# A change to a kernel

A Trainium2 kernel in raw Bass. Each change is traced through the code before it is run; then its result is given, and at the end why.

## The inputs

From the reference program:

~~~python
kernel_name = 'mk_decoder_preln_d4_seqx_r8_8ab293'
~~~

The reference program's inputs, by name, type and shape:

~~~text
x: float32 [2, 512, 128]
ctx_768: float32 [2, 32, 96]
L0_attn_Wq: float32 [128, 128]
L0_attn_Wk: float32 [128, 128]
L0_attn_Wv: float32 [128, 128]
L0_attn_Wo: float32 [128, 128]
L0_attn_q_scale: float32 [16]
L0_attn_k_scale: float32 [16]
L0_xattn_Wq: float32 [128, 128]
L0_xattn_bq: float32 [128]
L0_xattn_Wk: float32 [96, 128]
L0_xattn_bk: float32 [128]
L0_xattn_Wv: float32 [96, 128]
L0_xattn_bv: float32 [128]
L0_xattn_Wo: float32 [128, 128]
L0_xattn_bo: float32 [128]
L0_ffn_W_router: float32 [128, 4]
L0_ffn_W1: float32 [4, 128, 512]
L0_ffn_b1: float32 [4, 512]
L0_ffn_Wo: float32 [512, 128]
L0_ffn_bo: float32 [128]
L0_ffn_ln_gamma: float32 [128]
L0_ffn_ln_beta: float32 [128]
L1_attn_Wq: float32 [128, 128]
L1_attn_bq: float32 [128]
L1_attn_Wk: float32 [128, 128]
L1_attn_bk: float32 [128]
L1_attn_Wv: float32 [128, 128]
L1_attn_bv: float32 [128]
L1_attn_Wo: float32 [128, 128]
L1_attn_norm_w: float32 [8]
L1_xattn_Wq: float32 [128, 512]
L1_xattn_Wk: float32 [96, 512]
L1_xattn_Wv: float32 [96, 512]
L1_xattn_Wo: float32 [512, 128]
L1_xattn_bo: float32 [128]
L1_ffn_router_w: float32 [128, 9]
L1_ffn_router_b: float32 [9]
L1_ffn_w1: float32 [8, 128, 512]
L1_ffn_w2: float32 [8, 512, 128]
L2_attn_mask: bool [256, 256]
L2_attn_Wq: float32 [128, 128]
L2_attn_Wk: float32 [128, 128]
L2_attn_Wv: float32 [128, 128]
L2_attn_Wout: float32 [128, 128]
L2_xattn_Wq: float32 [128, 128]
L2_xattn_Wk: float32 [128, 96]
L2_xattn_Wv: float32 [128, 96]
L2_xattn_Wo: float32 [128, 128]
L2_xattn_bo: float32 [128]
L2_ffn_w_gate: float32 [512, 128]
L2_ffn_w_up: float32 [512, 128]
L2_ffn_w_down: float32 [128, 512]
L3_attn_qw: float32 [128, 128]
L3_attn_kw: float32 [128, 128]
L3_attn_vw: float32 [128, 128]
L3_attn_ow: float32 [128, 128]
L3_xattn_Wq: float32 [128, 128]
L3_xattn_bq: float32 [128]
L3_xattn_Wk: float32 [96, 128]
L3_xattn_bk: float32 [128]
L3_xattn_Wv: float32 [96, 128]
L3_xattn_bv: float32 [128]
L3_xattn_Wo: float32 [128, 128]
L3_xattn_bo: float32 [128]
L3_ffn_router_w: float32 [16, 128]
L3_ffn_router_bias: float32 [16]
L3_ffn_bank_mag: float32 [16, 128, 256]
L3_ffn_bank_freq: float32 [16, 128, 256]
L3_ffn_bank_phase: float32 [16, 256]
L3_ffn_bank_down: float32 [16, 256, 128]
L3_ffn_norm_w: float32 [128]
~~~

## The kernel

This version passes the check below. Parts that the changes do not touch are left out, as marked.

~~~python
import concourse.bass as bass
from concourse import mybir
from contextlib import ExitStack
F32 = mybir.dt.float32
BF16 = mybir.dt.bfloat16
ACT = mybir.ActivationFunctionType
ALU = mybir.AluOpType
AXIS = mybir.AxisListType
P = 128
BATCH, SEQ, D = 2, 512, 128
TILES = BATCH * SEQ // P
TPB = SEQ // P
BANK = 512
LN_EPS = 1e-5
HEADS, DH = 16, 8
GH = 4
HG = HEADS // GH
GROUPS = BATCH * HG
SLOTS = 2 * GH
PARTS = 6
SHIFT = PARTS * DH
STACK = 64
NEG = -1e30
KEYS, CTX_D = 32, 96
MAGIC = 12582912.0
BIG_INDEX = 1000.0
def spread(ap, axis, n):
    ap = ap.unsqueeze(axis)
    shape = list(ap.shape)
    shape[axis] = n
    return ap.to_broadcast(shape)
class Signal:
    def __init__(self, handle):
        self.handle, self.base = handle, 0
    def at(self, n):
        return n + self.base
    def close(self, total):
        self.base += total
class Chain:
    def __init__(self, engine, signal):
        self.engine, self.paced, self.count = engine, signal, 0
# ... lines 42 to 44 left out
    def finish(self):
        self.engine.wait_ge(self.paced.handle, self.paced.at(self.count))
# ... lines 47 to 49 left out
class Core:
# ... lines 51 to 57 stand in the diff
        self.stats = self.sbuf("bn_stats", [P, TILES, 6], F32)
# ... lines 59 to 61 left out
        self.minus_half = self.sbuf("minus_half", [P, 1], F32)
        self.ones = self.sbuf("ones", [P, P], F32)
        self.psum = ctx.enter_context(nc.psum_tensor("psum", [P, 8, BANK], F32))
        self.bank = [self.psum[:, i, :] for i in range(8)]
    def sbuf(self, name, shape, dt):
        return self.ctx.enter_context(self.nc.sbuf_tensor(name, shape, dt))
    def sig(self, name):
        if name not in self.signals:
            self.signals[name] = Signal(self.ctx.enter_context(self.nc.semaphore(name)))
        return self.signals[name]
def norm_vector(core, dve):
# ... lines 73 to 75 left out
    for half in range(BATCH):
# ... lines 77 to 86 left out
    for half in range(BATCH):
        dve.wait_ge(rstd.handle, rstd.at(half + 1))
        for t in range(half * TPB, (half + 1) * TPB):
            dve.tensor_scalar(core.xn[:, t, :], x[:, t, :], mv[:, t, 0:1], core.rstd[:, t:t + 1],
                              ALU.subtract, ALU.mult).then_inc(xn.handle, 1)
def norm_gpsimd(core, pool):
    var_eps, rstd = core.sig("ln_var_eps"), core.sig("ln_rstd")
    for half in range(BATCH):
        part = slice(half * TPB, (half + 1) * TPB)
# ... lines 96 to 104 stand in the diff
        if t % TPB == TPB - 1:
            last.then_inc(xnT_ps.handle, 1)
def norm_scalar(core, act):
    xnT_ps, xnT = core.sig("ln_xnT_ps"), core.sig("ln_xnT")
    for half in range(BATCH):
        act.wait_ge(xnT_ps.handle, xnT_ps.at(half + 1))
        act.copy(core.xnT[:, half * SEQ:(half + 1) * SEQ], core.bank[half][:, :]).then_inc(xnT.handle, 1)
def norm_close(core):
    for name, total in (("ln_stats", TILES), ("ln_aggr", TILES), ("ln_var_eps", BATCH), ("ln_rstd", BATCH),
                        ("ln_xn", TILES), ("ln_xnT_ps", BATCH), ("ln_xnT", BATCH)):
# ... lines 115 to 117 left out
        self.name, self.kind, self.causal, self.scale = name, kind, causal, scale
# ... lines 119 to 121 left out
def self_attention_project(core, cfg, w, w_sem, qk, v):
    nc = core.nc
    sig = core.sig
    proj, evac, norm_in, norm_out = sig("sa_proj"), sig("sa_evac"), sig("sa_norm_in"), sig("sa_norm_out")
    chain = sig("dve_chain")
    xnT, squared, tabled = sig("ln_xnT"), sig("sa_squared"), sig("sa_tabled")
# ... lines 128 to 131 left out
        norm2 = sbuf("norm2", [P, GROUPS * TPB, SLOTS])
        norm1 = sbuf("norm1", [P, GROUPS * TPB, SLOTS])
# ... lines 134 to 161 left out
        def sum_squares(dve, link, b):
            if cfg.kind == "silu":
                link(dve.tensor_tensor(squares[:, of(b)], rows[:, of(b)], rows[:, of(b)], ALU.mult))
            else:
                dve.wait_ge(squared.handle, squared.at(b + 1))
            link(dve.tensor_reduce(factor[:, of(b), :], squares[:, of(b)], AXIS.X, ALU.add))
            if cfg.kind == "silu":
                last = dve.tensor_scalar(norm2[:, of(b), :], factor[:, of(b), :], 1e-34, None, ALU.max)
            else:
                last = dve.tensor_scalar(norm2[:, of(b), :], factor[:, of(b), :], 1.0 / DH, 2.0 ** -23,
                                         ALU.mult, ALU.add)
            last.then_inc(norm_in.handle, 1)
# ... lines 174 to 265 left out
    if cfg.kind in ("silu", "square"):
# ... lines 267 to 272 left out
def square_heads(core, cfg, qk, v, attn):
    nc, sig = core.nc, core.sig
    softmax = cfg.kind != "square"
    stack_k, stack_q, k_ps, q_ps = sig("sa_stack_k"), sig("sa_stack_q"), sig("sa_turned"), sig("sa_turned_first")
# ... lines 277 to 279 left out
    exp_done, masked, pv_done = sig("weights_exp"), sig("sa_masked"), sig("sa_pv")
# ... lines 281 to 285 left out
    U = 2 * TPB
# ... lines 287 to 294 left out
        stack = [sbuf(f"stack{i}", [P, TPB, SLOTS, STACK], BF16) for i in range(2)]
        parts = sbuf("parts", [P, 3, TPB, SLOTS, DH], BF16)
        rest = sbuf("rest", [P, TPB, SLOTS, DH])
# ... lines 298 to 300 left out
        kT = sbuf("kT", [P, 3, 2, 2, SEQ], BF16)
        qT = sbuf("qT", [P, 3, 2, SEQ], BF16)
# ... lines 303 to 340 left out
        def stack_keys(dve, p, parts, done):
            h, m, lo = parts[:, 0], parts[:, 1], parts[:, 2]
            for i, part in enumerate((h, h, h, m, m, lo)):
                dve.tensor_copy(stack[p][:, :, GH:SLOTS, i * DH:(i + 1) * DH], part[:, :, GH:SLOTS, :])\
                   .then_inc(done.handle, 1)
        def stack_queries(engine, p, parts, done):
            h, m, lo = parts[:, 0], parts[:, 1], parts[:, 2]
            if softmax:
                engine.memset(stack[p][:, :, 0:GH, SHIFT:SHIFT + 3], 0.0).then_inc(done.handle, 1)
            for i, part in enumerate((h, m, lo, h, m, h)):
                engine.tensor_copy(stack[p][:, :, 0:GH, i * DH:(i + 1) * DH], part[:, :, 0:GH, :])\
                      .then_inc(done.handle, 1)
        def take_v(pool, g, p):
            if not (isinstance(g, int) and g < 2):
                wait_alone(pool, pv_done, (g - 1) * TPB)
            pool.tensor_copy(v_now[p][:, :, :, 0:DH],
                             v[:, bass.ds(g, 1), :, :].rearrange("p o t (h d) -> p (o t) h d", d=DH))\
                .then_inc(v_ready.handle, 1)
        def make_stack(pool, g, p):
            steps = [(g - 1) * CHAINED]
            def link(instruction):
                instruction.then_inc(pool_chain.handle, 1)
                steps[0] += 1
                wait_alone(pool, pool_chain, steps[0])
# ... lines 365 to 399 left out
        def scores(pe, g, i, first=False):
# ... lines 401 to 495 left out
        def copy_keys(act, g):
            act.wait_ge(k_ps.handle, k_ps.at(g + 1))
            for half in range(2):
                rows = slice(half * STACK, (half + 1) * STACK)
                act.copy(kT[rows, bass.ds(g % 3, 1), half, :, :].rearrange("p o a s -> p (o a) s"),
                         transposed(7)[rows, :, :]).then_inc(k_ready.handle, 1)
        def copy_queries(act, g):
            act.wait_ge(q_ps.handle, q_ps.at(g + 1))
            act.copy(qT[:, bass.ds(g % 3, 1), :, :].rearrange("p o a s -> p (o a) s"), transposed(7))\
               .then_inc(q_ready.handle, 1)
# ... lines 506 to 666 left out
    for s, total in ((stack_k, LAST * PARTS), (stack_q, LAST * Q_READY), (first_k, PARTS), (first_q, Q_READY),
                     (k_ps, GROUPS), (q_ps, GROUPS),
                     (k_ready, 2 * GROUPS), (q_ready, GROUPS), (st_done, GROUPS * U), (exp_done, GROUPS * U),
                     (pv_done, GROUPS * TPB), (o_copied, GROUPS), (o_ps, GROUPS), (o_done, GROUPS),
                     (v_ready, GROUPS), (filled, 8), (zeroed, 6), (pool_chain, LAST * CHAINED)):
        s.close(total)
    if softmax:
        for s, total in ((s_done, GROUPS * S), (max_done, GROUPS * S), (shift, GROUPS), (q2_ps, GROUPS),
                         (q2_ready, GROUPS), (inv_done, GROUPS)):
            s.close(total)
# ... lines 677 to 689 stand in the diff
    laid_out = [sig(f"streamed{i}") for i in range(3)]
    ring_full, max_done, shift = sig("sa_ring"), sig("sa_max"), sig("sa_shift")
    q2_ready, st_done, stack_q = sig("sa_q2"), sig("scores_ps"), sig("sa_stack_q")
    exp_done, masked, pv_done = sig("weights_exp"), sig("sa_masked"), sig("sa_pv")
# ... lines 694 to 697 left out
    U = 2 * TPB
    S = 12 if cfg.causal else 16
# ... lines 700 to 706 stand in the diff
    SLOW = cfg.kind != "plain"
    E = GH
    stacks = nc.dram_tensor(f"{cfg.name}_stacks", (GROUPS // 2, 2, PARTS, 2, P // 4, SEQ), BF16).ap()
    PLACES = (((0, 3, 1), (3, 2, 1), (5, 1, 1)), ((1, 3, 2), (2, 2, 2), (0, 1, 1)))
    with ExitStack() as ctx:
        def sbuf(name, shape, dt=F32):
            return ctx.enter_context(nc.sbuf_tensor(f"{cfg.name}_{name}", shape, dt))
        scratch = sbuf("scratch", [P, TPB * 2 * P]) if SLOW else None
        norm2, norm1, factor = [sbuf(name, [P, TILES * 2 * HEADS]) if cfg.kind == "silu" else None
# ... lines 716 to 718 left out
        stack = [sbuf(f"stack{i}", [P, TPB, 2, 2, 2, STACK], BF16) for i in range(2)]
        key_stack = sbuf("key_stack", [P, TPB, 2, 2, 2, STACK], BF16)
        key_rest = [sbuf(f"key_rest{i}", [P, TPB, GH, DH]) for i in range(2)]
        rest = [sbuf(f"rest{i}", [P, TPB, GH, DH]) for i in range(2)]
        v_now = [sbuf(f"v_now{i}", [P, TPB, GH, 32]) for i in range(2)]
        kT, qT = core.kT, core.qT
# ... lines 725 to 730 left out
        def score_steps():
            steps = []
            for qt in range(TPB):
                width = (qt + 1) * P if cfg.causal else SEQ
# ... lines 735 to 737 left out
        def steps_at(g, u):
            if u <= 3:
                first, last = [AHEAD + n * (S - AHEAD) // 3 for n in (u - 1, u)]
                return [(g + 1, i) for i in range(first, last)] if g + 1 <= LAST else []
            first, last = [n * AHEAD // (U - 3) for n in (u - 4, u - 3)]
            return [(g + 2, i) for i in range(first, last)] if g + 2 <= LAST else []
        def ring_order():
            order = [("scores", 0, i) for i in range(S)] + [("k", 1, 0), ("q", 1, 0)]
            order += [("scores", 1, i) for i in range(BEFORE_Q2)] + [("q2", 0, 0)]
            order += [("scores", 1, i) for i in range(BEFORE_Q2, AHEAD)]
# ... lines 748 to 755 stand in the diff
                        order.append(("q2", g + 1, 0))
            return order + [("out", LAST, 0)]
        order = ring_order()
        place = {item: n for n, item in enumerate(order)}
        def ring_bank(item):
            return core.bank[RING[place[item] % 3]]
        def wait_emptied(pe, item):
            if place[item] < 3:
                return
            kind, g, i = order[place[item] - 3]
# ... lines 766 to 788 left out
        def two_bytes(bank):
            return bank[:, :].bitcast(BF16).rearrange("p (a s) -> p a s", a=2)
# ... lines 791 to 807 left out
        def few_of(b):
            return slice(b * TPB * 2 * HEADS, (b + 1) * TPB * 2 * HEADS)
# ... lines 810 to 812 left out
        def sum_squares(dve, link, b):
            dve.wait_ge(evac.handle, evac.at(2 * TPB * (b + 1)))
            squares = by_channel(scratch[:, :])
            total = factor[:, few_of(b)].rearrange("p (x e) -> p x e", e=E)
            link(dve.tensor_tensor(scratch[:, :], flat[:, of(b)], flat[:, of(b)], ALU.mult))
            for half in (DH // 2, DH // 4):
                link(dve.tensor_tensor(squares[:, :, 0:half, :], squares[:, :, 0:half, :],
                                       squares[:, :, half:2 * half, :], ALU.add))
            link(dve.tensor_tensor(total, squares[:, :, 0, :], squares[:, :, 1, :], ALU.add))
            dve.tensor_scalar(norm2[:, few_of(b)], factor[:, few_of(b)], 1e-34, None, ALU.max)\
               .then_inc(norm_in.handle, 1)
# ... lines 824 to 838 left out
        def rotate(dve, link, b, n):
            def pairs(a):
# ... lines 841 to 857 left out
        def finish_heads(dve, link, b, n):
            if cfg.kind == "silu":
                scale_heads(dve, link, b, n)
            elif cfg.kind == "rope":
# ... lines 862 to 892 stand in the diff
            high, mid, low = [stack[g // 2 % 2][:, :, g % 2, :, :, SHIFT + i].rearrange("p t a h -> p t (a h)")
                              for i in range(3)]
            link(pool.tensor_scalar(top, top, -1.0, None, ALU.mult))
            link(pool.tensor_copy(high, top))
            link(pool.tensor_tensor(left, top, high, ALU.subtract))
            link(pool.tensor_copy(mid, left))
            pool.tensor_tensor(low, left, mid, ALU.subtract).then_inc(shift.handle, 1)
        def take_v(pool, g):
            pool.wait_ge(evac.handle, evac.at(2 * TPB * (g // HG + 1)))
            if g >= 2:
                pool.wait_ge(pv_done.handle, pv_done.at((g - 1) * TPB))
            pool.tensor_copy(v_now[g % 2][:, :, :, 0:DH], v[:, g, :, :].rearrange("p t (h d) -> p t h d", d=DH))\
                .then_inc(v_ready.handle, 1)
# ... lines 906 to 911 left out
        def pool_group(pool, link, g):
            for u in range(1, U + 1):
# ... lines 914 to 917 left out
                if cfg.causal and u == U and g < LAST:
                    mask_weights(pool, g + 1, 0)
                if u == 2 and g < LAST:
# ... lines 921 to 931 stand in the diff
                          start=True, stop=True).then_inc(proj.handle, 1)
        def turn(pe, p):
            wait_ready(pe, p // 2)
            if p == 1:
                pe.wait_ge(evac.handle, evac.at(2 * (TPB + 1)))
            else:
                wait_emptied(pe, ("turn", p, 0))
            for t in range(TPB):
                last = pe.transpose(turned_bank(p)[:, t * P:(t + 1) * P], qk[:, p, t, :], core.ident)
            last.then_inc(turned.handle if p == 1 else ring_full.handle, 1)
        def transpose_stacks(pe, out, a, g, done):
# ... lines 943 to 945 left out
            last.then_inc(done.handle, 1)
        def first_T(pe):
# ... lines 948 to 961 stand in the diff
        def scores(pe, g, i):
            item = ("scores", g, i)
# ... lines 964 to 970 stand in the diff
                    pe.wait_ge(laid_out[g // 2 % 3].handle, laid_out[g // 2 % 3].at(LAYOUTS * 16))
            wait_emptied(pe, item)
            half = heads[0] % 2
            tile = dict(tile_position=(half * STACK, 0))
# ... lines 975 to 1020 left out
        def tensor_group(pe, g):
            for u in range(1, U + 1):
                if u < U:
                    scores_T(pe, g, u)
                elif g < LAST:
# ... lines 1026 to 1033 stand in the diff
                    output_T(pe, g - 1)
                if u == 6 and g < LAST:
# ... lines 1036 to 1038 left out
        def weights(act, g, u):
            kt, pair = divmod(u, 2)
            act.wait_ge(st_done.handle, st_done.at(g * U + u + 1))
# ... lines 1042 to 1045 left out
            act.activation(probs[(g * TPB + kt) % 3][:, 2 * pair:2 * pair + 2, q_from:SEQ],
                           core.psum[:, b0:b0 + 2, 0:SEQ - q_from], ACT.Exp, scale=cfg.scale)\
               .then_inc(exp_done.handle, 1)
        def evacuate(act):
            func = ACT.Silu if cfg.kind == "silu" else ACT.Copy
            for t in range(TILES):
                b, tb = divmod(t, TPB)
                act.wait_ge(proj.handle, proj.at(t + 1))
                ps = core.bank[2 + t % 4]
                act.activation(qk[:, 2 * b:2 * b + 2, tb, :], ps[:, 0:256].rearrange("p (a c) -> p a c", a=2), func)\
# ... lines 1056 to 1065 stand in the diff
            else:
                wait_filled(act, ("turn", p, 0))
            if p == 3:
                act.wait_ge(parts_out.handle, parts_out.at(16 * 6))
            act.copy(split[:, p % 2, 0, :], turned_bank(p)[:, :]).then_inc(high_done.handle, 1)
# ... lines 1071 to 1080 stand in the diff
        def copy_output(act, g):
            act.wait_ge(pv_done.handle, pv_done.at((g + 1) * TPB))
            act.copy(oT[:, :], core.bank[6][:, :]).then_inc(o_copied.handle, 1)
        def scalar_group(act, g):
            for u in range(1, U):
# ... lines 1086 to 1095 stand in the diff
                weights(act, g + 1, 0)
        def take_rest(dve, p):
            if p > 1:
                wait_filled(dve, ("turn", p, 0))
            dve.wait_ge(high_done.handle, high_done.at(p))
            dve.tensor_tensor(remains[p % 2][:, :], turned_bank(p)[:, :], split[:, p % 2, 0, :], ALU.subtract)\
               .then_inc(rest_done.handle, 1)
        def take_low(dve, p):
            dve.wait_ge(mid_done.handle, mid_done.at(p))
            dve.tensor_tensor(split[:, p % 2, 2, :], remains[p % 2][:, :], split[:, p % 2, 1, :], ALU.subtract)\
               .then_inc(low_done.handle, 1)
# ... lines 1107 to 1110 left out
        def maxima(dve, g, i):
            item = ("scores", g, i)
            qt, heads, width = score_steps()[i]
# ... lines 1114 to 1127 left out
        def vector_group(dve, link, g):
# ... lines 1129 to 1140 stand in the diff
            @block.sync
            def _(sp):
                for p in range(1, GROUPS // 2):
                    for n, made in enumerate((high_done, mid_done, low_done)):
                        sp.wait_ge(made.handle, made.at(p))
                        store_part(sp, p, n)
                    sp.wait_ge(parts_out.handle, parts_out.at(16 * 6 * p))
                    if p == 3:
                        sp.wait_ge(st_done.handle, st_done.at(2 * U))
                    lay_out(sp, p)
            @block.gpsimd
            def _(pool):
# ... lines 1153 to 1163 stand in the diff
                    pool.memset(a, value).then_inc(filled.handle, 1)
                for p in range(2):
                    pool.memset(v_now[p][:, :, :, DH:32], 0.0).then_inc(filled.handle, 1)
# ... lines 1167 to 1175 stand in the diff
                    mask_weights(pool, 0, 0)
                for g in range(GROUPS):
                    pool_group(pool, link, g)
# ... lines 1179 to 1186 stand in the diff
                    scores(pe, 0, i)
                second_T(pe)
                for i in range(BEFORE_Q2):
# ... lines 1190 to 1198 left out
            @block.scalar
# ... lines 1200 to 1208 stand in the diff
                for g in range(GROUPS):
# ... lines 1210 to 1212 left out
            def _(dve):
                norm_vector(core, dve)
# ... lines 1215 to 1228 stand in the diff
                        take_low(dve, 1)
# ... lines 1230 to 1232 left out
                for g in range(GROUPS):
                    vector_group(dve, link, g)
# ... lines 1235 to 1251 stand in the diff
        s.close(total)
    if cfg.causal:
        masked.close(GROUPS * U)
def self_attention_out(core, cfg, w, attn):
    nc, sig = core.nc, core.sig
    ps, attnT_ready, done, added = sig("out_turned"), sig("xa_o"), sig("out_ps"), sig("out_added")
    with nc.sbuf_tensor(f"{cfg.name}_attnT", [P, TILES * P], F32) as attnT, nc.Block() as block:
# ... lines 1259 to 1293 left out
def self_attention(core, cfg, w, w_sem):
    with core.nc.sbuf_tensor(f"{cfg.name}_qk", [P, GROUPS // cfg.side, TPB, cfg.side * SLOTS * DH], F32) as qk, \
            core.nc.sbuf_tensor(f"{cfg.name}_v", [P, GROUPS, TPB, GH * DH], F32) as v, \
            core.nc.sbuf_tensor(f"{cfg.name}_attn", [P, TILES * HG, GH * DH], F32) as attn:
# ... lines 1298 to 1311 left out
        at, self.cols = 0, {}
        for part, width in (("wq", self.inner), ("wo", self.inner), ("bo", D), ("bq", self.chunks),
                            ("bk", self.chunks), ("bv", self.inner)):
# ... lines 1315 to 1324 left out
def prepare_context(core, cfgs, w, w_sem, ctx_w, ctx_sem):
    nc, sig = core.nc, core.sig
# ... lines 1327 to 1329 left out
    at = BATCH * KEYS + BATCH * P
    wk, wv = {}, {}
    for cfg in cfgs:
# ... lines 1333 to 1336 left out
    for cfg in cfgs:
# ... lines 1338 to 1343 left out
    with nc.sbuf_tensor("cx_k_rows", [P, len(cfgs), 4, BATCH * KEYS], F32) as k_rows, \
            nc.sbuf_tensor("cx_v_rows", [P, len(cfgs), BATCH, BANK], F32) as v_rows, nc.Block() as block:
# ... lines 1346 to 1361 left out
        def _(act):
            act.wait_ge(v_done.handle, v_done.at(len(cfgs)))
            for n, cfg in enumerate(cfgs):
                for b in range(BATCH):
                    act.copy(v_rows[:, n, b, 0:cfg.inner], v_ps[cfg.name, b]).then_inc(v_copied.handle, 1)
        def mask_values(engine, n, b):
# ... lines 1368 to 1371 left out
            return engine.tensor_tensor(core.vbd[cfg.name][:, b, :, :], rows, mask, ALU.mult)
        def add_value_bias(engine, n, b):
            rows = v_rows[:, n, b, 0:cfgs[n].inner]
# ... lines 1375 to 1380 stand in the diff
                    if cfgs[n].biased:
                        pool.wait_ge(w_sem[cfgs[n].name], 16)
                        add_value_bias(pool, n, b).then_inc(v_biased.handle, 1)
                        pool.wait_ge(v_biased.handle, v_biased.at(biased.index(n) * BATCH + b + 1))
                    mask_values(pool, n, b).then_inc(v_made.handle, 1)
# ... lines 1386 to 1391 stand in the diff
                dve.wait_ge(w_sem[cfg.name], 16)
                for c in range(cfg.chunks):
                    src = k_ps[cfg.name][:, c * BATCH * KEYS:(c + 1) * BATCH * KEYS]
# ... lines 1395 to 1420 left out
    for s, total in ((v_copied, len(cfgs) * BATCH), (v_biased, len(biased) * BATCH), (v_made, len(on_gpsimd) * BATCH)):
        s.close(total)
    chain.close(count[0])
def cross_attention(core, cfg, w, w_sem):
    nc, sig = core.nc, core.sig
    H, C, PK = cfg.heads, cfg.chunks, cfg.prob_chunks
# ... lines 1427 to 1429 left out
    exp_done, inv_done, prob, pT_ps, pT_ready = (sig("weights_exp"), sig("weights_inv"), sig("xa_prob"), sig("xa_pT_ps"),
                                                 sig("xa_pT"))
    o_ps, o_ready, out_ps, out_read, chain = (sig("out_turned"), sig("xa_o"), sig("out_ps"), sig("out_added"),
                                              sig("dve_chain"))
    nan_in, nan_ps, replaced, xnT = sig("xa_nan_in"), sig("xa_nan_ps"), sig("xa_replaced"), sig("ln_xnT")
    kbd, vbd, cols = core.kbd[cfg.name], core.vbd[cfg.name], cfg.cols
    WIDTH = H * KEYS
# ... lines 1437 to 1441 left out
        qT = sbuf("qT", [P, C, TILES * P])
# ... lines 1443 to 1495 left out
        def project(pe, t):
            pe.wait_ge(o_ready.handle, o_ready.at(t + 1))
            if t >= 2:
                pe.wait_ge(out_read.handle, out_read.at(t - 1))
            for c in range(C):
                last = pe.matmul(core.bank[4 + t % 2][:, 0:D], oT[:, c, t * P:(t + 1) * P],
                                 w[:, cols["wo"]][:, c * D:(c + 1) * D], start=c == 0, stop=c == C - 1)
            last.then_inc(out_ps.handle, 1)
# ... lines 1504 to 1638 left out
    for s, total in ((q_ps, BATCH * C), (q_ready, BATCH * C), (s_ps, TILES), (minus_max, TILES), (inv_done, TILES), (top_done, TILES), (x_biased, 1),
                     (exp_done, TILES), (prob, TILES), (pT_ps, TILES), (pT_ready, TILES),
                     (o_ps, TILES), (o_ready, TILES), (out_ps, TILES), (out_read, TILES), (chain, count[0])):
        s.close(total)
    if cfg.guarded:
        for s, total in ((clip_done, TILES), (nan_in, 1), (nan_ps, 1), (replaced, BATCH)):
# ... lines 1645 to 1653 left out
def router_tensor(core, pe, router, n, done, bank=2):
    xnT = core.sig("ln_xnT")
# ... lines 1656 to 1665 left out
    nc, sig = core.nc, core.sig
# ... lines 1667 to 1790 left out
    for s, total in ((logits_ps, 1), (picked, 1), (masked, E), (mT_ps, E * BATCH), (mT_ready, E * BATCH),
                     (oT_ps, BATCH), (oT_ready, BATCH), (h_ps, C * BATCH), (h_ready, C * BATCH), (y_ps, BATCH),
                     (var_eps, 1), (rstd, 1), (chain, count[0])):
# ... lines 1794 to 1797 left out
    nc, sig = core.nc, core.sig
# ... lines 1799 to 1810 left out
        rest = sbuf("rest", [P, TILES, N])
# ... lines 1812 to 1816 left out
        def load(sp, e, p, later=False):
# ... lines 1818 to 1825 left out
        def up(pe, e, p, half_e, first=False):
# ... lines 1827 to 1834 left out
        def down(pe, e, p, half_e, first=False):
# ... lines 1836 to 1925 left out
    for s, total in ((logits_ps, 1), (exp_in, 1), (exp_out, 1), (w1_in[0], 16 * E // 2), (w1_in[1], 16 * E // 2),
                     (w2_in[0], 16 * E // 2), (w2_in[1], 16 * E // 2), (up_ps, E * C), (h_ready, E * C),
                     (y_ps, E * BATCH), (y_read, E * BATCH), (chain, count[0])):
# ... lines 1929 to 1932 left out
    nc, sig = core.nc, core.sig
# ... lines 1934 to 2087 left out
    for s, total in ((sums_in, 1), (x_gate_ready, 1), (sums_ps, 1), (wq_ready, 3), (xq_ready, TILES), (xT_ps, BATCH), (xT_ready, BATCH),
                     (gu_ps, TILES), (gate_ready, TILES), (gu_read, TILES), (hq_ready, TILES), (hT_ps, TILES),
                     (hT_ready, TILES), (y_ps, TILES), (scaled, TILES), (chain, count[0])):
# ... lines 2091 to 2099 left out
def routed_experts(core, w, w_sem, up_dram, down_dram, out):
    nc, sig = core.nc, core.sig
# ... lines 2102 to 2117 left out
    exp_done, ln_done, z_done, u_done, k_done, block_known = sig("ff_exp"), sig("ff_ln"), sig("ff_z"), sig("ff_u"), sig("ff_k"), sig("ff_block_known")
# ... lines 2119 to 2150 left out
        before = sbuf("before", [P, N])
# ... lines 2152 to 2162 left out
        second = sbuf("second", [P, B])
# ... lines 2164 to 2556 left out
                count[0] = link.count
# ... lines 2558 to 2570 stand in the diff
        layout, n_consts = constants_layout()
        const = core.sbuf("constants", [P, n_consts], F32)
        core.const = {name: const[:, cols] for name, cols in layout.items()}
        core.ident, core.keep_k = core.const["ident"], core.const["keep_k"]
        core.rope_cos, core.rope_sin = core.const["rope_cos"], core.const["rope_sin"]
        core.rope_half_cos, core.rope_half_sin = core.const["rope_half_cos"], core.const["rope_half_sin"]
        core.ident_bf_t = core.sbuf("ident_bf", [P, P], BF16)
        core.mask_q_t = core.sbuf("mask_q_bf", [P, P], BF16)
        core.mask_k_t = core.sbuf("mask_k_bf", [P, P], BF16)
        core.mask_halves = core.sbuf("mask_halves_bf", [P, 2, P], BF16)
        core.ident_halves = core.sbuf("ident_halves_bf", [P, STACK], BF16)
# ... lines 2582 to 2587 stand in the diff
            w_sem[name] = ctx.enter_context(nc.semaphore(f"loaded_{name}"))
        core.kbd, core.vbd = {}, {}
        for cfg in CROSS:
            core.kbd[cfg.name] = core.sbuf(f"{cfg.name}_kbd", [P, BATCH, cfg.chunks, cfg.heads_per_chunk * KEYS], F32)
            core.vbd[cfg.name] = core.sbuf(f"{cfg.name}_vbd", [P, BATCH, max(cfg.chunks, cfg.prob_chunks), P], F32)
# ... lines 2593 to 2611 stand in the diff
                dve.tensor_copy(core.ident_halves[:, :], core.const["ident_halves"]).then_inc(made, 1)
                dve.tensor_copy(core.ident_bf, core.ident).then_inc(made, 1)
                dve.tensor_copy(core.mask_q, core.const["mask_q"]).then_inc(made, 1)
                dve.tensor_copy(core.mask_k, core.const["mask_k"]).then_inc(made, 1)
                dve.wait_ge(made, 7)
        run_layers(core, w, w_sem, streamed, out)
        with nc.Block() as block:
            @block.sync
            def _(sp):
                for name in packs:
# ... lines 2622 to 2649 left out
    layout, n = constants_layout()
# ... lines 2651 to 2710 left out
    packs = {}
# ... lines 2712 to 2721 left out
    ctx = get("ctx_768")
# ... lines 2723 to 2726 left out
    for cfg in CROSS:
        prefix, turned = by_layer[cfg.name]
        wq, wk, wv, wo = [get(prefix + n).T if turned else get(prefix + n) for n in ("Wq", "Wk", "Wv", "Wo")]
        packs["context"] += [wk, wv]
        packs[cfg.name] = [wq, wo.reshape(cfg.chunks, P, D).transpose(1, 0, 2).reshape(P, -1), rows(get(prefix + "bo"))]
# ... lines 2732 to 2771 left out
~~~

## The check

Each version is built for the chip and then run in the instruction-level simulator with its race detector on. The run must end, and the outputs must be finite and agree with the reference within bounds. A version can fail by a data race, a semaphore race, a deadlock, NaN or inf, wrong values, a read of memory that it has not written, or a refusal by the build. The simulator fills memory that was never written with NaN and refuses most reads of bytes that still belong to an earlier tile. The race detector takes semaphore waits and drains, with what follows from them, as order. Queue order serves between TensorE's matmuls and transposes, except in the row-tile case below; on another engine it does not order a compute instruction's write after an earlier compute instruction's read, whatever the distance. It also counts as data races, when nothing orders them, two engines on one PSUM bank and 32-partition quadrant, reads included; two matmuls from different row tiles of one tiling mode into one bank and quadrant; and two Pool instructions in which different Q7 cores both read or both write the same 16 partitions, the cores being counted from each operand's start partition. A wait on an engine's compute instruction covers its earlier compute instructions. Most reads of SBUF or PSUM bytes last written under another tensor's name are refused, padding included.

## Change 1, to the kernel above

~~~diff
--- before.py
+++ after.py
@@ -51,7 +51,6 @@
     def __init__(self, nc, ctx):
         self.nc, self.ctx = nc, ctx
         self.signals = {}
-        self.tails_filled = False
         self.x = self.sbuf("x_resid", [P, TILES, D], F32)
         self.xn = self.sbuf("x_normed", [P, TILES, D], F32)
         self.xnT = self.sbuf("x_normed_T", [P, TILES * P], F32)
@@ -96,9 +95,9 @@
         pool.wait_ge(var_eps.handle, var_eps.at(half + 1))
         pool.tensor_tensor(core.rstd[:, part], core.var_eps[:, part],
                            core.minus_half[:, 0:1].to_broadcast([P, TPB]), ALU.pow).then_inc(rstd.handle, 1)
-def norm_tensor(core, pe):
+def norm_tensor(core, pe, *halves):
     xn, xnT_ps = core.sig("ln_xn"), core.sig("ln_xnT_ps")
-    for t in range(TILES):
+    for t in [b * TPB + n for b in halves or range(BATCH) for n in range(TPB)]:
         pe.wait_ge(xn.handle, xn.at(t + 1))
         last = pe.transpose(core.bank[t // TPB][:, (t % TPB) * P:(t % TPB + 1) * P],
                             core.xn[:, t, :], core.ident)
@@ -677,13 +676,12 @@
     else:
         masked.close(GROUPS * U)
     dve_chain.close(CHAINED + (GROUPS * SHIFT_CHAINED if softmax else 0))
-TWO_ONES = 1.0019378662109375
 def softmax_attention(core, cfg, w, w_sem, qk, v, attn):
     nc, sig = core.nc, core.sig
     proj, evac, norm_in, norm_out = sig("sa_proj"), sig("sa_evac"), sig("sa_norm_in"), sig("sa_norm_out")
     xnT, ready, dve_chain = sig("ln_xnT"), sig("sa_ready"), sig("dve_chain")
-    stack_k, first_ps, first_copied, second_copied = (sig("sa_stack_k"), sig("sa_turned_first"), sig("sa_first"),
-                                                      sig("sa_second"))
+    stack_k, first_ps, second_copied = sig("sa_stack_k"), sig("sa_turned_first"), sig("sa_second")
+    first_copied = [sig("sa_first"), sig("sa_rooted")]
     turned, high_done, rest_done = sig("sa_turned"), sig("sa_high"), sig("sa_rest")
     mid_done, low_done = sig("sa_mid"), sig("sa_low")
     parts_out = sig("sa_parts_out")
@@ -700,7 +698,8 @@
     LAST = GROUPS - 1
     AHEAD = 8 if cfg.causal else 10
     RING = (0, 1, 7)
-    BEFORE_Q2, TURN_AT = 3, {1: 2, 4: 3}
+    BEFORE_Q2, TURN_AT = 3, {(0, 6): 2, (1, 3): 3}
+    FINISH_AT = (1, 3, 5)
     STACKED, LAYOUTS = 3, 4
     FILLS = 7
     LATER = GROUPS // 2 - 1
@@ -748,8 +747,8 @@
             for g in range(GROUPS):
                 for u in range(1, U + 1):
                     order += [("scores", *step) for step in steps_at(g, u)]
-                    if g == 1 and u in TURN_AT:
-                        order.append(("turn", TURN_AT[u], 0))
+                    if (g, u) in TURN_AT:
+                        order.append(("turn", TURN_AT[g, u], 0))
                     if u == 5 and g > 0:
                         order.append(("out", g - 1, 0))
                     if u == 6 and g < LAST:
@@ -862,31 +861,35 @@
                 rotate(dve, link, b, n)
         def stack_parts(engine, link, src, to, left, high, mid, low, done):
             def places(at):
-                return to[:, :, at[1]:at[-1] + 1:max(1, at[-1] - at[1]) if len(at) == 3 else 1, :]
+                return to[:, :, :, at[1]:at[-1] + 1:max(1, at[-1] - at[1]) if len(at) == 3 else 1, :]
             def thrice(at):
-                return spread(to[:, :, at[0], :], 2, len(at) - 1)
-            first, second = to[:, :, high[0], :], to[:, :, mid[0], :]
-            link(engine.tensor_copy(first.rearrange("p (t a) d -> p t a d", t=TPB), src))
+                return spread(to[:, :, :, at[0], :], 3, len(at) - 1)
+            first, second = to[:, :, :, high[0], :], to[:, :, :, mid[0], :]
+            link(engine.tensor_copy(first, src))
             engine.tensor_copy(places(high), thrice(high)).then_inc(done.handle, 1)
-            link(engine.tensor_tensor(left, src, first.rearrange("p (t a) d -> p t a d", t=TPB), ALU.subtract))
-            link(engine.tensor_copy(second.rearrange("p (t a) d -> p t a d", t=TPB), left))
+            link(engine.tensor_tensor(left, src, first, ALU.subtract))
+            link(engine.tensor_copy(second, left))
             engine.tensor_copy(places(mid), thrice(mid)).then_inc(done.handle, 1)
-            engine.tensor_tensor(to[:, :, low, :].rearrange("p (t a) d -> p t a d", t=TPB), left,
-                                 second.rearrange("p (t a) d -> p t a d", t=TPB), ALU.subtract).then_inc(done.handle, 1)
-        def channels(p, kq, half):
+            engine.tensor_tensor(to[:, :, :, low, :], left, second, ALU.subtract).then_inc(done.handle, 1)
+        def pairs_of(g):
+            return slice(g * GH // 2, (g + 1) * GH // 2)
+        def queries_stacked(g):
+            return 2 * STACKED * (g + 1 if g < 2 else g // 2 + 2)
+        def channels(p, kq, half, pairs):
             at = kq * STACK + half * 32
-            return qk[:, p, :, at:at + 32].rearrange("p t (d e) -> p t e d", d=DH)
-        def stack_of(a, half):
-            return a[:, :, :, :, half, 0:PARTS * DH].rearrange("p t g a (i d) -> p (t g a) i d", d=DH)
-        def stack_queries(pool, link, p, half):
+            return qk[:, p, :, at:at + 32].rearrange("p t (d e) -> p t e d", d=DH)[:, :, pairs, :]
+        def stack_of(a, half, pairs):
+            every = a.rearrange("p t g a h c -> p t (g a) h c")
+            return every[:, :, pairs, half, 0:PARTS * DH].rearrange("p t e (i d) -> p t e i d", d=DH)
+        def stack_queries(pool, link, p, half, pairs=slice(0, GH)):
             if p >= 2 and half == 0:
                 wait_filled(pool, ("q2", 2 * p - 3, 0))
             wait_ready(pool, p // 2)
-            stack_parts(pool, link, channels(p, 0, half), stack_of(stack[p % 2], half), rest[half][:, :, :, :],
-                        (1, 3, 5), (2, 4), 0, stack_q)
-        def stack_keys(dve, link, half):
-            stack_parts(dve, link, channels(0, 1, half), stack_of(key_stack, half), key_rest[half][:, :, :, :],
-                        (0, 1, 2), (3, 4), 5, stack_k)
+            stack_parts(pool, link, channels(p, 0, half, pairs), stack_of(stack[p % 2], half, pairs),
+                        rest[half][:, :, pairs, :], (1, 3, 5), (2, 4), 0, stack_q)
+        def stack_keys(dve, link, half, pairs):
+            stack_parts(dve, link, channels(0, 1, half, pairs), stack_of(key_stack, half, pairs),
+                        key_rest[half][:, :, pairs, :], (0, 1, 2), (3, 4), 5, stack_k)
         def make_shift(pool, link, g):
             pool.wait_ge(max_done.handle, max_done.at((g + 1) * S))
             top, left = maxes[g % 2][:, :, :], shift_rest[:, :, :]
@@ -921,11 +924,10 @@
                     take_v(pool, g + 1)
                 if u == 6 and (g + 3) // 2 < GROUPS // 2:
                     stack_queries(pool, link, (g + 3) // 2, (g + 1) % 2)
-        def project(pe):
+        def project(pe, b):
             pe.wait_ge(w_sem, 16)
-            for t in range(TILES):
-                if t % TPB == 0:
-                    pe.wait_ge(xnT.handle, xnT.at(t // TPB + 1))
+            pe.wait_ge(xnT.handle, xnT.at(b + 1))
+            for t in range(b * TPB, (b + 1) * TPB):
                 if t >= 4:
                     pe.wait_ge(evac.handle, evac.at(2 * (t - 3)))
                 pe.matmul(core.bank[2 + t % 4][:, 0:384], core.xnT[:, t * P:(t + 1) * P], w[:, W_QKV],
@@ -948,14 +950,16 @@
             pe.wait_ge(filled.handle, filled.at(5))
             pe.wait_ge(stack_k.handle, stack_k.at(2 * STACKED))
             transpose_stacks(pe, two_bytes(core.bank[6]), key_stack, 0, first_ps)
-            pe.wait_ge(stack_q.handle, stack_q.at(2 * STACKED))
+            pe.wait_ge(stack_q.handle, stack_q.at(queries_stacked(0)))
             transpose_stacks(pe, two_bytes(core.bank[7]), stack[0], 0, first_ps)
         def second_T(pe):
+            pe.wait_ge(stack_k.handle, stack_k.at(4 * STACKED))
+            pe.wait_ge(stack_q.handle, stack_q.at(queries_stacked(1)))
             for item, a in ((("k", 1, 0), key_stack), (("q", 1, 0), stack[0])):
                 wait_emptied(pe, item)
                 transpose_stacks(pe, two_bytes(ring_bank(item)), a, 1, ring_full)
         def shifted_T(pe, g):
-            pe.wait_ge(stack_q.handle, stack_q.at(2 * STACKED * (g // 2 + 1)))
+            pe.wait_ge(stack_q.handle, stack_q.at(queries_stacked(g)))
             pe.wait_ge(shift.handle, shift.at(g + 1))
             wait_emptied(pe, ("q2", g, 0))
             transpose_stacks(pe, two_bytes(ring_bank(("q2", g, 0))), stack[g // 2 % 2], g, ring_full)
@@ -964,7 +968,8 @@
             qt, heads, width = score_steps()[i]
             if i == 0:
                 if g == 0:
-                    pe.wait_ge(first_copied.handle, first_copied.at(2))
+                    for copied in first_copied:
+                        pe.wait_ge(copied.handle, copied.at(1))
                 elif g == 1:
                     pe.wait_ge(second_copied.handle, second_copied.at(2))
                 else:
@@ -1026,8 +1031,8 @@
                     scores_T(pe, g + 1, 0)
                 for step in steps_at(g, u):
                     scores(pe, *step)
-                if g == 1 and u in TURN_AT:
-                    turn(pe, TURN_AT[u])
+                if (g, u) in TURN_AT:
+                    turn(pe, TURN_AT[g, u])
                 if u == 1 and g > 0:
                     values(pe, g - 1, TPB - 1)
                 if u == 5 and g > 0:
@@ -1056,10 +1061,9 @@
                    .then_inc(evac.handle, 1)
                 act.activation(v[:, b * HG:(b + 1) * HG, tb, :], ps[:, 256:384].rearrange("p (g c) -> p g c", g=HG),
                                func).then_inc(evac.handle, 1)
-            if cfg.kind == "silu":
-                for b in range(BATCH):
-                    act.wait_ge(norm_in.handle, norm_in.at(b + 1))
-                    act.activation(norm1[:, few_of(b)], norm2[:, few_of(b)], ACT.Sqrt).then_inc(norm_out.handle, 1)
+        def take_root(act, b):
+            act.wait_ge(norm_in.handle, norm_in.at(b + 1))
+            act.activation(norm1[:, few_of(b)], norm2[:, few_of(b)], ACT.Sqrt).then_inc(norm_out.handle, 1)
         def take_high(act, p):
             if p == 1:
                 act.wait_ge(turned.handle, turned.at(1))
@@ -1071,10 +1075,12 @@
         def take_mid(act, p):
             act.wait_ge(rest_done.handle, rest_done.at(p))
             act.copy(split[:, p % 2, 1, :], remains[p % 2][:, :]).then_inc(mid_done.handle, 1)
-        def copy_first(act):
-            for n, to in enumerate((kT, qT)):
-                act.wait_ge(first_ps.handle, first_ps.at(n + 1))
-                act.copy(to[:, 0, 0, :, :], two_bytes(core.bank[6 + n])).then_inc(first_copied.handle, 1)
+        def copy_keys(act):
+            act.wait_ge(first_ps.handle, first_ps.at(1))
+            act.copy(kT[:, 0, 0, :, :], two_bytes(core.bank[6])).then_inc(first_copied[0].handle, 1)
+        def copy_queries(dve):
+            dve.wait_ge(first_ps.handle, first_ps.at(2))
+            dve.tensor_copy(qT[:, 0, 0, :, :], two_bytes(core.bank[7])).then_inc(first_copied[1].handle, 1)
         def copy_shifted(act, g):
             wait_filled(act, ("q2", g, 0))
             act.copy(q2T[g % 2][:, :, :], two_bytes(ring_bank(("q2", g, 0)))).then_inc(q2_ready.handle, 1)
@@ -1086,10 +1092,10 @@
                 weights(act, g, u)
                 if u == 1 and g > 0:
                     copy_output(act, g - 1)
-                if g == 1 and u in TURN_AT:
-                    take_high(act, TURN_AT[u])
-                if g == 1 and u - 1 in TURN_AT:
-                    take_mid(act, TURN_AT[u - 1])
+                if (g, u) in TURN_AT:
+                    take_high(act, TURN_AT[g, u])
+                if (g, u - 1) in TURN_AT:
+                    take_mid(act, TURN_AT[g, u - 1])
                 if u == 6 and g < LAST:
                     copy_shifted(act, g + 1)
             if g < LAST:
@@ -1129,12 +1135,12 @@
             for u in range(1, U + 1):
                 for step in steps_at(g, u):
                     maxima(dve, *step)
-                if g == 0 and u in (2, 4, 6):
-                    finish_heads(dve, link, 1, u // 2 - 1)
-                if g == 1 and u in TURN_AT:
-                    take_rest(dve, TURN_AT[u])
-                if g == 1 and u - 2 in TURN_AT:
-                    take_low(dve, TURN_AT[u - 2])
+                if g == 0 and u in FINISH_AT:
+                    finish_heads(dve, link, 1, FINISH_AT.index(u))
+                if (g, u) in TURN_AT:
+                    take_rest(dve, TURN_AT[g, u])
+                if (g, u - 2) in TURN_AT:
+                    take_low(dve, TURN_AT[g, u - 2])
                 if u == 5 and g > 0:
                     finish(dve, g - 1)
         with nc.Block() as block:
@@ -1153,11 +1159,6 @@
                 norm_gpsimd(core, pool)
                 link = Chain(pool, pool_chain)
                 pool.wait_ge(norm_done.handle, norm_done.at(BATCH))
-                if not core.tails_filled:
-                    for half in range(2):
-                        at = slice(half * STACK + STACK // 2, (half + 1) * STACK)
-                        for a, value in ((qT, 0.0), (kT, TWO_ONES)):
-                            link(pool.memset(a[at, 1:3, :, :, :].rearrange("p n g a s -> p (n g a s)").bitcast(F32), value))
                 tails = [a[:, :, :, :, :, SHIFT:STACK].rearrange("p t g a h c -> p (t g a h) c")
                          for a in (*stack, key_stack)]
                 for a, value in zip(tails, (0.0, 0.0, 1.0)):
@@ -1167,9 +1168,11 @@
                 pool.wait_ge(filled.handle, filled.at(5))
                 for p in range(2):
                     pool.memset(v_now[p][:, :, :, DH:DH + 1], 1.0).then_inc(filled.handle, 1)
-                for half in range(2):
-                    stack_queries(pool, link, 0, half)
-                take_v(pool, 0)
+                for g in range(2):
+                    for half in range(2):
+                        stack_queries(pool, link, 0, half, pairs_of(g))
+                    if g == 0:
+                        take_v(pool, 0)
                 stack_queries(pool, link, 1, 0)
                 make_shift(pool, link, 0)
                 if cfg.causal:
@@ -1179,8 +1182,9 @@
                 counts["pool"] = link.count
             @block.tensor
             def _(pe):
-                norm_tensor(core, pe)
-                project(pe)
+                for b in range(BATCH):
+                    norm_tensor(core, pe, b)
+                    project(pe, b)
                 turn(pe, 1)
                 first_T(pe)
                 for i in range(S):
@@ -1200,9 +1204,13 @@
             def _(act):
                 norm_scalar(core, act)
                 evacuate(act)
+                if cfg.kind == "silu":
+                    take_root(act, 0)
                 take_high(act, 1)
-                copy_first(act)
+                copy_keys(act)
                 take_mid(act, 1)
+                if cfg.kind == "silu":
+                    take_root(act, 1)
                 act.preload_act_table_set("exp_and_others")
                 copy_shifted(act, 0)
                 weights(act, 0, 0)
@@ -1215,14 +1223,17 @@
                 link = Chain(dve, dve_chain)
                 if cfg.kind == "silu":
                     dve.wait_ge(w_sem, 16)
-                    for b in range(BATCH):
-                        sum_squares(dve, link, b)
+                    sum_squares(dve, link, 0)
                 for n in range(3):
                     finish_heads(dve, link, 0, n)
                 wait_ready(dve, 0)
-                for half in range(2):
-                    stack_keys(dve, link, half)
+                for g in range(2):
+                    for half in range(2):
+                        stack_keys(dve, link, half, pairs_of(g))
                 take_rest(dve, 1)
+                if cfg.kind == "silu":
+                    sum_squares(dve, link, 1)
+                copy_queries(dve)
                 for i in range(S):
                     maxima(dve, 0, i)
                     if i == 2:
@@ -1235,17 +1246,16 @@
                 finish(dve, LAST)
                 counts["dve"] = link.count
     norm_close(core)
-    core.tails_filled = True
     if SLOW:
         ready.close(BATCH)
     if cfg.kind == "silu":
         norm_in.close(BATCH)
         norm_out.close(BATCH)
-    for s, total in ((proj, TILES), (evac, 2 * TILES), (stack_k, 2 * STACKED), (first_ps, 2), (first_copied, 2),
+    for s, total in ((proj, TILES), (evac, 2 * TILES), (stack_k, 4 * STACKED), (first_ps, 2), *[(copied, 1) for copied in first_copied],
                      (second_copied, 2), (turned, 1), (high_done, LATER), (rest_done, LATER),
                      (mid_done, LATER), (low_done, LATER), (ring_full, len(order)),
                      (max_done, GROUPS * S), (shift, GROUPS), (q2_ready, GROUPS), (st_done, GROUPS * U),
-                     (stack_q, STACKED * GROUPS), (exp_done, GROUPS * U), (pv_done, GROUPS * TPB),
+                     (stack_q, STACKED * (GROUPS + 2)), (exp_done, GROUPS * U), (pv_done, GROUPS * TPB),
                      (o_copied, GROUPS), (o_done, GROUPS), (inv_done, GROUPS), (v_ready, GROUPS),
                      (filled, FILLS), (pool_chain, counts["pool"]), (dve_chain, counts["dve"]),
                      (parts_out, 16 * 6 * LATER), *[(one, LAYOUTS * 16) for one in laid_out]):
@@ -1375,6 +1385,7 @@
             return engine.tensor_tensor(rows, rows, w[cfgs[n].name][:, cfgs[n].cols["bv"]], ALU.add)
         @block.gpsimd
         def _(pool):
+            pool.wait_ge(core.consts_loaded, 16)
             for n in on_gpsimd:
                 for b in range(BATCH):
                     pool.wait_ge(v_copied.handle, v_copied.at(n * BATCH + b + 1))
@@ -1386,6 +1397,7 @@
         @block.vector
         def _(dve):
             link = Chain(dve, chain)
+            dve.wait_ge(core.consts_loaded, 16)
             dve.wait_ge(k_done.handle, k_done.at(len(cfgs)))
             for n, cfg in enumerate(cfgs):
                 pack, cols = w[cfg.name], cfg.cols
@@ -2558,13 +2570,15 @@
     norm_close(core)
 def constants_layout():
     at, layout = 0, {}
-    for name, width in (("ident", P), ("mask_q", P), ("mask_k", P), ("keep_k", P), ("iota", 16),
+    for name, width in (("ident", P), ("mask_halves", 2 * P), ("ident_halves", STACK), ("mask_q", P), ("mask_k", P),
+                        ("keep_k", P), ("iota", 16),
                         ("rope_cos", 512), ("rope_sin", 512), ("rope_half_cos", 256), ("rope_half_sin", 256),
                         ("head_mask8", 16), ("row_mask8", 512), ("head_mask64", 8), ("row_mask64", 512),
-                        ("head_mask32", 4), ("row_mask32", 128), ("mask_halves", 2 * P), ("ident_halves", STACK)):
+                        ("head_mask32", 4), ("row_mask32", 128)):
         layout[name] = slice(at, at + width)
         at += width
     return layout, at
+TWO_ONES = 1.0019378662109375
 def decoder(nc, x_in, consts, packs, streamed, out):
     with ExitStack() as ctx:
         core = Core(nc, ctx)
@@ -2582,6 +2596,7 @@
         core.ident_bf, core.mask_q, core.mask_k = core.ident_bf_t[:, :], core.mask_q_t[:, :], core.mask_k_t[:, :]
         loaded = ctx.enter_context(nc.semaphore("inputs_loaded"))
         made = ctx.enter_context(nc.semaphore("constants_made"))
+        core.consts_loaded = ctx.enter_context(nc.semaphore("consts_loaded"))
         w, w_sem = {}, {}
         for name, ap in packs.items():
             w[name] = core.sbuf(f"w_{name}", [ap.shape[0], ap.shape[1]], F32)
@@ -2593,19 +2608,33 @@
         core.turned = ctx.enter_context(ExitStack())
         core.kT = core.turned.enter_context(nc.sbuf_tensor("heads_kT", [P, 3, 2, 2, SEQ], BF16))
         core.qT = core.turned.enter_context(nc.sbuf_tensor("heads_qT", [P, 3, 2, 2, SEQ], BF16))
+        pool_filled = core.sig("sa_filled").handle
+        core.sig("sa_filled").close(4)
+        def fill_tails(engine, turned, value, done):
+            for half in range(2):
+                at = slice(half * STACK + STACK // 2, (half + 1) * STACK)
+                two = turned[at, 1:3, :, :, :].rearrange("p n g a s -> p (n g a s)").bitcast(F32)
+                engine.memset(two, value).then_inc(done, 1)
         with nc.Block() as block:
             @block.sync
             def _(sp):
                 sp.dma_start(core.x[:, :, :], x_in.rearrange("b (t p) d -> p (b t) d", p=P)).then_inc(loaded, 16)
-                sp.dma_start(const[:, :], consts).then_inc(loaded, 16)
-                for name, ap in packs.items():
+                first = layout["keep_k"].start
+                sp.dma_start(const[:, 0:first], consts[:, 0:first]).then_inc(loaded, 16)
+                for n, (name, ap) in enumerate(packs.items()):
+                    if n == 1:
+                        sp.dma_start(const[:, first:], consts[:, first:]).then_inc(core.consts_loaded, 16)
                     sp.dma_start(w[name][:, :], ap).then_inc(w_sem[name], 16)
             @block.gpsimd
             def _(pool):
-                pool.memset(core.minus_half[:, :], -0.5).then_inc(made, 1)
-                pool.memset(core.ones[:, :], 1.0).then_inc(made, 1)
+                pool.memset(core.minus_half[:, :], -0.5).then_inc(pool_filled, 1)
+                pool.memset(core.ones[:, :], 1.0).then_inc(pool_filled, 1)
+                pool.wait_ge(pool_filled, 2)
+                fill_tails(pool, core.qT, 0.0, pool_filled)
+                pool.wait_ge(pool_filled, 4)
             @block.vector
             def _(dve):
+                fill_tails(dve, core.kT, TWO_ONES, made)
                 dve.wait_ge(loaded, 32)
                 dve.tensor_copy(core.mask_halves[:, :, :].rearrange("p a c -> p (a c)"), core.const["mask_halves"])\
                    .then_inc(made, 1)
~~~

### Trace

1. Hunks in order.
- `Core`: `tails_filled` goes.
- `norm_tensor`: gains `*halves`.
- `TWO_ONES`: moves to just above `decoder`.
- Signals: `first_copied` becomes two, `sa_first` and `sa_rooted`.
- `TURN_AT` is keyed by (g, u). `FINISH_AT = (1, 3, 5)`. `ring_order` follows.
- `channels`, `stack_of`, `stack_queries`, `stack_keys`: take a slice of pairs. `queries_stacked` is new.
- `project(pe, b)`, `first_T`, `second_T`, `shifted_T`, `scores`: new waits.
- `take_root` leaves `evacuate`. `copy_first` splits into ACT `copy_keys` and DVE `copy_queries`.
- Pool tail fills of `qT`, `kT` move to `decoder`. `close` totals change.
- `prepare_context`: two waits on `consts_loaded`.
- Constants: reordered and loaded by two DMAs. `sa_filled` gets base 4.

2. `norm_tensor`: `halves=(0,)` is truthy, giving t = 0..3; (1,) gives 4..7; with no halves, 0..7. PE now runs norm 0, project 0, norm 1, project 1. Does ACT block it? `norm_scalar` half 0 needs `xnT_ps` 1, which PE gives before `project(0)`; t = 0..3 there need no `evac`. ACT then waits for `xnT_ps` 2, and PE reaches it. ACT reads bank 0 before PE writes banks 2..5 and bank 1, since `project(0)` first waits for `xnT.at(1)`. For t = 4, `evac.at(2)` is met by `evacuate`.

3. Keys. `stack_parts` gives three increments per call. DVE makes four calls: `stack_k` 6 after group 0 and 12 after group 1. `first_T` waits for 6, `second_T` for `4 * STACKED` = 12, close 12. The stack is [P, t, g, a, h, 64]; merging (g a) gives e = 0..3, and `pairs_of(0)` = 0:2, `pairs_of(1)` = 2:4, exactly g = 0 and g = 1. PE reading g = 0 while DVE writes g = 1 touches different bytes.

4. Queries. Pool: four calls (12), `stack_queries(1, 0)` (15), then at u = 6 with g = 0..4: (1,1), (2,0), (2,1), (3,0), (3,1), giving 30. Close is 3 * 10 = 30. `queries_stacked`: 6, 12, 18, 18, 24, 24, 30, 30; p = 1 is whole at 18, p = 2 at 24, p = 3 at 30. Reuse of `stack[0]` by p = 2 waits for `("q2", 1, 0)` filled, the last read of its old contents. Reuse of `rest[0]` by p = 1: its first `link` waits on a Pool instruction issued after the older `low` subtraction, and a wait covers earlier ones.

5. Shapes. Is the new access pattern legal? For `high = (1, 3, 5)` the destination is t 4 step 512, e 2 step 128, n 2 step 16, d 8 step 1: four dims inside the partition, the source the same with n step 0. The Trainium skill's SBUF page describes an operand as a start address with a 4-D layout and a separate channel count, so a copy fits. The `tensor_tensor` calls have t, e, d: three dims, within the three-pattern form. `src` already needed three such dims. All operands start at partition 0.

6. Split first copy. `copy_queries` reads bank 7 on DVE as bf16 after `first_ps` 2; `copy_keys` reads bank 6 on ACT after `first_ps` 1. PE may write bank 7 while ACT reads bank 6: separate banks. Bank 7 is also `RING[2]`, and place 2 has no `wait_emptied`. Can `scores(0, 2)` overwrite it early? `scores(0, 0)` waits for both `copied.at(1)` first, so no. Each new signal closes at 1.

7. Cycle through silu. DVE: `sum_squares(0)`, finish 0, keys, `take_rest(1)`, `sum_squares(1)`, `copy_queries`. ACT: evacuate, root 0, `take_high(1)`, `copy_keys`, `take_mid(1)`, root 1. Root 0 feeds finish 0, then `turn(1)`, then `take_high(1)`. Keys feed `first_T`; `take_rest` feeds `take_mid`; `sum_squares(1)` feeds root 1. No cycle, provided `scale_heads` waits for `norm_out.at(b + 1)`; that line is left out. Scratch reuse follows the completed links of the key stacks.

8. Turns. In the causal case g = 0 emits scores(1,8), (1,9), (1,10), (1,11), then (2,0) at u = 4, (2,1), (2,2) at 5, (2,3) at 6, `turn 2`, `q2 1`, then (2,4), (2,5). PE's `turn(2)` needs `ready` 2; DVE produces it at u = 5 after maxima of steps already issued. The place three before the turn is (2,1), also taken by u = 5. ACT: `weights(0, 6)`, whose `scores_T` precedes the turn on PE, then `take_high(2)`, then `copy_shifted(1)`, matching ring order. `take_mid(2)` falls at u = 7, inside `range(1, U)`; `take_low(2)` at u = 8, inside `range(1, U + 1)`. For p = 3: high at (1,3), mid (1,4), low (1,5). All run once.

9. Reuse by p = 3: `split[1]` waits for `parts_out.at(96)`. SP issues p = 2 stores only after its own 96 wait, so 96 has one meaning. `remains[1]` was last read by `take_mid(1)` and `take_low(1)`; `low_done` 1 leads through SP and `parts_out` to `high_done` 3, which `take_rest(3)` waits for.

10. Fills. `made`: two `kT` memsets plus five copies = 7, all on DVE. `pool_filled`: 2 then 4; `close(4)` gives base 4, so later `filled.at(5)` is 9. Pool memsets at partition 32 use other Q7 cores than the full memsets did; `pool.wait_ge(pool_filled, 2)` separates them. The halves 32..63 and 96..127 are disjoint. `TWO_ONES` is two bf16 ones, and slots 1 and 2 are filled before any layout DMA. FILLS: 3 + 2 + 2 = 7.

11. Constants. `loaded` reaches 32 from x and the first part, which holds ident, mask_halves, ident_halves, mask_q and mask_k, every source of the DVE copies. The rest, from `keep_k`, is ordered only by the waits in `prepare_context`. Does any earlier block read `keep_k` or a rope table? `run_layers` and `mask_weights` are left out, so this stays open. Both Pool and DVE wait there, and the masks it reads come after.

12. Weighing. Counts, ring order, bank reuse and chains all close. The riskiest new access is the second constant part read before `consts_loaded`; in the printed lines it is closed by `pool.wait_ge(core.consts_loaded, 16)` and its DVE twin. Next is DVE's read of bank 7, closed by the two `copied.at(1)` waits. The forecast is a pass, with a data race on late constants as the remaining risk.

Verdict before the run: it passes the check (chance of passing: 75 in 100).

### Result

The version passed the check.

## Why change 1 passed

A near version failed with a semaphore race:

~~~text
SemaphoreRace: Pool (I-74) waits for semaphore $101 constants_made >= 2, which can be met by Pool (I-71) (incremented it to 1), Pool (I-72) (incremented it to 2) and also by DVE (I-79) (incremented it to 3), DVE (I-80) (incremented it to 4): on hardware the wait may pass after either.
~~~

From that version to this one:

~~~diff
--- before.py
+++ after.py
@@ -2610,5 +2610,5 @@
         core.qT = core.turned.enter_context(nc.sbuf_tensor("heads_qT", [P, 3, 2, 2, SEQ], BF16))
         pool_filled = core.sig("sa_filled").handle
-        core.sig("sa_filled").close(2)
+        core.sig("sa_filled").close(4)
         def fill_tails(engine, turned, value, done):
             for half in range(2):
@@ -2628,9 +2628,9 @@
             @block.gpsimd
             def _(pool):
-                pool.memset(core.minus_half[:, :], -0.5).then_inc(made, 1)
-                pool.memset(core.ones[:, :], 1.0).then_inc(made, 1)
-                pool.wait_ge(made, 2)
+                pool.memset(core.minus_half[:, :], -0.5).then_inc(pool_filled, 1)
+                pool.memset(core.ones[:, :], 1.0).then_inc(pool_filled, 1)
+                pool.wait_ge(pool_filled, 2)
                 fill_tails(pool, core.qT, 0.0, pool_filled)
-                pool.wait_ge(pool_filled, 2)
+                pool.wait_ge(pool_filled, 4)
             @block.vector
             def _(dve):
@@ -2643,5 +2643,5 @@
                 dve.tensor_copy(core.mask_q, core.const["mask_q"]).then_inc(made, 1)
                 dve.tensor_copy(core.mask_k, core.const["mask_k"]).then_inc(made, 1)
-                dve.wait_ge(made, 9)
+                dve.wait_ge(made, 7)
         run_layers(core, w, w_sem, streamed, out)
         with nc.Block() as block:
~~~

The likeliest break was the start-up block of `decoder`, where Pool and DVE now both fill tails at once. Before the change, Pool's two memsets and DVE's five copies all incremented `made`, and only DVE waited, for the full total of 2 + 5 = 7. No smaller set of increments could meet that wait.

The near version added `pool.wait_ge(made, 2)` while DVE's two `fill_tails` memsets incremented the same semaphore without waiting for anything. The message names this: Pool (I-71, I-72) or DVE (I-79, I-80) can meet Pool's wait at I-74. The rule behind the message: an increment that a wait did not count, and that could meet it in place of those it counted, must be ordered after the wait or after the increments that the wait counted, and DVE's two were ordered after neither.

Here `pool.memset(core.ones[:, :], 1.0).then_inc(pool_filled, 1)` and its neighbour move Pool's increments to `sa_filled`. Pool alone raises it in this block: 2 memsets, `wait_ge(pool_filled, 2)`, 2 fills, `wait_ge(pool_filled, 4)`. `made` now gets 2 + 5 = 7 increments, all from DVE, matching `dve.wait_ge(made, 7)`. `core.sig("sa_filled").close(4)` makes the later `filled.at(5)` mean 9, so the four early increments cannot stand in for the attention's fills.

The trace in hindsight. Step 10 decided it: it recounts `made` as 7, "all on DVE", `pool_filled` as 2 then 4, and the base as 4. It treated the wait for 2 as separating Q7 cores and did not spell out that a wait on a semaphore shared with DVE's unordered increments would race; step 12 ranked other accesses as riskier. Step 7 rested on the left-out `scale_heads` for the `norm_out` wait. Step 11 left open whether `mask_weights` or another early block reads a late constant; the pass settles, for the simulator, that no such read raced in the run. Neither doubt is settled for a chip, which was not run.

To carry over. When a start-up block gains a wait for a partial count, list every engine that increments that semaphore. If another engine's unordered increments can reach the count, a semaphore raised by the waiting engine alone keeps it sound, with its base and the old total recounted.
